# A change to a kernel

A Trainium2 kernel in raw Bass. Each change is traced through the code before it is run; then its result is given, and at the end why.

## The inputs

From the reference program:

~~~python
kernel_name = 'mk_conv_attn_hybrid_d2_conv_nchw128_r2_8d187c'
~~~

The reference program's inputs, by name, type and shape:

~~~text
x: float32 [4, 64, 32, 32]
L0_conv_gamma: float32 [64]
L0_conv_beta: float32 [64]
L0_conv_W_in: float32 [256, 64]
L0_conv_conv_w: float32 [128, 1, 4]
L0_conv_conv_b: float32 [128]
L0_conv_W_x: float32 [36, 128]
L0_conv_W_dt: float32 [128, 4]
L0_conv_b_dt: float32 [128]
L0_conv_A_log: float32 [128, 16]
L0_conv_D_skip: float32 [128]
L0_conv_W_out: float32 [64, 128]
L0_conv_W_p: float32 [64, 64]
L0_conv_b_p: float32 [64]
L0_conv_s1: float32 [1]
L0_conv_s2: float32 [1]
L1_attn_Wq: float32 [64, 64]
L1_attn_Wk: float32 [64, 64]
L1_attn_Wv: float32 [64, 64]
L1_ffn_ffn_w1: float32 [33, 19, 64, 256]
L1_ffn_ffn_b1: float32 [33, 19, 256]
L1_ffn_ffn_w2: float32 [33, 19, 256, 64]
L1_ffn_ffn_b2: float32 [33, 19, 64]
L1_ffn_wq: float32 [33, 19, 64, 64]
L1_ffn_wk: float32 [33, 19, 64, 64]
L1_ffn_wv: float32 [33, 19, 64, 64]
L1_ffn_wo: float32 [33, 19, 64, 64]
L1_ffn_attn_mask: bool [33, 19]
L1_ffn_ffn_mask: bool [33, 19]
~~~

## The kernel

This version passes the check below. Parts that the changes do not touch are left out, as marked.

~~~python
import concourse.bass as bass
from concourse import mybir
from contextlib import ExitStack
FP32 = mybir.dt.float32
BF16 = mybir.dt.bfloat16
I32 = mybir.dt.int32
U32 = mybir.dt.uint32
U8 = mybir.dt.uint8
ALU = mybir.AluOpType
ACT = mybir.ActivationFunctionType
AX = mybir.AxisListType
B, C, L = 4, 64, 1024
DI, NS, DR = 128, 16, 4
NSEQ = 2 * B
NSTEP, NOPS, HID = 33, 19, 256
XW = L + 4
HALF = 512
# ... lines 18 to 20 left out
SCALE = float(C) ** -0.5
IDN, PAIR, CEN, MEAN, CAUS, SELV, IOTA, PERM = 0, 128, 256, 384, 512, 640, 672, 744
CONSTW = PERM + C
MASKW = -(-NSTEP * NOPS // 4)
def atleast(eng, sem, value):
    if not isinstance(value, int) or value > 0:
        eng.wait_ge(sem, value)
# ... lines 28 to 30 left out
class Attention:
    GRP = T2C // 128
    def __init__(self, nc, ctx, w, causal, bufs=None):
        tag = "l1_" if causal else "ex_"
        def sb(name, shape):
            return ctx.enter_context(nc.sbuf_tensor(tag + name, shape, FP32))
        def ps(name, shape):
            return ctx.enter_context(nc.psum_tensor(tag + name, shape, FP32))
        def sem(name):
            return ctx.enter_context(nc.semaphore(tag + name))
# ... lines 41 to 54 left out
        self.turned, self.pts_dve, self.pts_act = sem("turned"), sem("pts_dve"), sem("pts_act")
# ... lines 56 to 58 left out
        for sem, count in counts:
            eng.sem_inc(sem, count)
    def prime_pe(self, pe):
        for sem, count in ((self.q_full, 4), (self.k_full, 4), (self.v_full, 4), (self.s_full, 2 * self.GRP),
                           (self.turned, 4 * self.GRP), (self.o_full, self.GRP)):
            pe.sem_inc(sem, count)
    def prime_act(self, act):
        for sem, count in ((self.q_out, 4), (self.v_act, 2), (self.p_done, 2 * self.GRP), (self.pts_act, 2 * self.GRP), (self.rb_out, self.GRP)):
            act.sem_inc(sem, count)
    def prime_dve(self, dve):
        for sem, count in ((self.k_out, 4), (self.v_dve, 2), (self.nm_done, 2 * self.GRP), (self.pts_dve, 2 * self.GRP),
                           (self.rc_done, self.GRP), (self.o_out, self.GRP)):
# ... lines 71 to 88 left out
        return sum(len(self.halves(v)) for v in range(g)) if self.causal else 2 * g
# ... lines 90 to 103 left out
    def pe_project_v(self, pe, k, src, wv, quads):
        nc = self.nc
        for m in quads:
            atleast(pe, (self.v_dve, self.v_act)[m % 2], 2 * k + m // 2)
            for j in range(4):
                g = 4 * m + j
                last = nc.tensor.matmul((self.ob, self.rb)[m % 2][:, j * 128:(j + 1) * 128],
                                        src[:, g * 128:(g + 1) * 128], wv[:, :], start=True, stop=True)
            last.then_inc(self.v_full, 1)
    def act_project(self, act, k, chunks):
        for c in chunks:
            act.wait_ge(self.q_full, 4 * k + c + 1)
            self.nc.scalar.activation(self.qt[:, c * HALF:(c + 1) * HALF], self.pt[:, 0:HALF], ACT.Copy,
                                      scale=SCALE).then_inc(self.q_out, 1)
# ... lines 118 to 132 left out
    def pe_scores(self, pe, k, g):
# ... lines 134 to 138 left out
        for a in range(0, plain, HALF):
            m = min(HALF, plain - a)
            for r in range(2):
                rows = slice(C * r, C * r + C)
                last = nc.tensor.matmul(self.s[r][:, o + a:o + a + m], self.qt[rows, g * 128:(g + 1) * 128],
# ... lines 144 to 146 left out
        if self.causal:
            for r in range(2):
                rows = slice(C * r, C * r + C)
# ... lines 150 to 154 left out
    def pe_turn(self, pe, k, g, r):
        nc = self.nc
        pe.wait_ge(self.p_done, 2 * (self.GRP * k + g) + r + 1)
        if g == 0 and r == 0 and not self.causal:
            pe.wait_ge(self.q_out, 4 * k + 4)
            pe.wait_ge(self.k_out, 4 * k + 4)
        for h, (a, m) in enumerate(self.halves(g)):
            if r == 0 and not (self.small(g) and self.small(g - 1)):
                atleast(pe, self.pts_act, self.evacs_done(k, g))
            if r == 0 and self.small(g - 1):
                atleast(pe, self.pts_dve, self.evacs_done(k, g))
            if r == 1 and self.small(g):
                atleast(pe, self.pts_act, self.evacs_done(k, g))
            if r == 1 and not self.small(g):
                pe.wait_ge(self.pts_dve, self.evacs_done(k, g) + len(self.halves(g)))
            o = self.turn_start(g, r)
            for j in range(a, a + m, 128):
                last = nc.tensor.transpose(self.pt[:, o + j:o + j + 128], self.p[g % 2][r][:, j:j + 128],
                                           self.w["cst"][:, IDN:IDN + 128])
            last.then_inc(self.turned, 1)
    def pe_values(self, pe, k, g, early=None):
        nc, p, bank = self.nc, g // 8, (self.ob, self.rb)[g % 2]
# ... lines 177 to 191 left out
        for j in range(n):
            for r in range(2):
                last = nc.tensor.matmul(bank[C * r:C * r + C, 0:128], self.vv[:, p * 8 + j, r, :],
# ... lines 195 to 225 left out
    def dve_turned(self, dve, k, g):
        for h, (a, m) in enumerate(self.halves(g)):
            dve.wait_ge(self.turned, self.turns_done(k, g, 0) + h + 1)
            atleast(dve, self.o_full, self.GRP * k + g - 1)
            self.nc.vector.tensor_copy(self.pts[g % 2][0][:, a:a + m], self.pt[:, a:a + m]).then_inc(self.pts_dve, 1)
# ... lines 231 to 270 left out
        bank = (self.ob, self.rb)[g % 2]
# ... lines 272 to 297 left out
def build_all(nc, w, inp, scr, out):
    ctx = ExitStack()
    with ctx:
        def sb(name, shape, dt=FP32):
            return ctx.enter_context(nc.sbuf_tensor(name, shape, dt))
        def ps(name, shape):
# ... lines 304 to 313 stand in the diff
        gate = [gate_all[:, i * L:(i + 1) * L] for i in range(2)]
        dt_all = sb("dt_all", [DI, 2 * L])
        dt = [dt_all[:, i * L:(i + 1) * L] for i in range(2)]
        dtu_all = sb("dtu_all", [DI, 2 * L])
        dtu = [dtu_all[:, i * L:(i + 1) * L] for i in range(2)]
        yg = [sb(f"yg_{i}", [DI, L]) for i in range(2)]
        bcs = [sb(f"bcs_{i}", [128, HALF]) for i in range(2)]
        da = [sb(f"da_{i}", [DI, L]) for i in range(NDA)]
        hh_all = sb("hh_all", [DI, NHH * L])
        hh = [hh_all[:, i * L:(i + 1) * L] for i in range(NHH)]
        hc = [sb(f"hc_{i}", [DI, L]) for i in range(NHC)]
        cc = [sb(f"cc_{i}", [DI, L]) for i in range(NCC)]
# ... lines 326 to 331 stand in the diff
        b_full, dbu_done, da_done, scan_done = sem("b_full"), sem("dbu_done"), sem("da_done"), sem("scan_done")
        pooled_done, hc_done, hc_used = sem("pooled_done"), sem("hc_done"), sem("hc_used")
        y_free, xm_done = sem("y_free"), sem("xm_done")
        px_full = [sem(f"px_full{h}") for h in range(2)]
        px_free = [sem(f"px_free{h}") for h in range(2)]
        u_done, bc_done = sem("u_done"), sem("bc_done")
# ... lines 338 to 343 stand in the diff
        ident, xs = w["cst"][:, IDN:IDN + 128], w["xs"]
        def half(h):
# ... lines 346 to 357 stand in the diff
        def full(s, piece):
            if s == 0:
                return {X: 1, DT: 2, ADD: 3}[piece]
            return 3 + 5 * (s - 1) + outs_before(s - 1) + piece
        def bc_at(s, h):
            return px[h][:, :] if s else pb[1][:, h * HALF:(h + 1) * HALF]
        def full_gate(q):
            return full(q + 1, GATE if q < LAST else X)
        def full_out(b):
            return full(2 * b + 3, ADD) + 1 if b < B - 1 else full_gate(LAST) + 1
        def freed(s):
            return 1 + 2 * (s - 1) + outs_before(s - 1) if s else 0
        def freed_out(b):
            return freed(2 * b + 3) + 2 if b < B - 1 else freed(NSEQ)
        cst = w["cst"]
        nat = gate[1][:, :].rearrange("p (s c) -> p s c", c=128)
        NCA, NCB, NBC, NO, NP_, NQ, NK, NV = range(8)
# ... lines 375 to 380 left out
        sval = sb("sval", [2, 1])
        mixed_done, wp_out = sem("mixed_done"), sem("wp_out")
        a_in, bc0_full = sem("a_in"), [sem(f"bc0_full{h}") for h in range(2)]
        stats, mv = sb("stats", [128, 2, 2, 6]), sb("mv", [128, 2, 2])
        gm, gdev, grs = sb("gm", [128, 2]), sb("gdev", [128, 2]), sb("grs", [128, 2])
        z0, zn = [dbu[p] for p in range(2)], [hh[p] for p in range(2)]
        sq, sd = [dt[1], u2[1]], [dtu[1], yg[1]]
        aff = [[hc[0], hc[1]], [dt[1], dtu[1]]]
# ... lines 389 to 399 stand in the diff
            sem("gsd_done"), sem("grs_done"), sem("z0_done"), sem("dev_done"), sem("sq_done"), sem("var_done"))
        sd_done, rs_done, zn_done, lo_set, hi_set, aff_done = (
            sem("sd_done"), sem("rs_done"), sem("zn_done"), sem("lo_set"), sem("hi_set"), sem("aff_done"))
        xs_in = [sem(f"xs_in{s}") for s in range(NSEQ)]
        late_turned, late_out, wpg_done, wp_full = sem("late_turned"), sem("late_out"), sem("wpg_done"), sem("wp_full")
        sel_done, small_done, skip_set = sem("sel_done"), sem("small_done"), sem("skip_set")
        def xs_at(s):
            return ((s % 2) * B + s // 2) * XW
        xst, vv_at = w["xst"], (B + 2) * XW
# ... lines 409 to 414 left out
        at = Attention(nc, ctx, w, True, bufs)
# ... lines 416 to 450 left out
        wa = [store[:, 128 * i:128 * i + 128] for i in range(4)]
        w1, w2 = store[:, 512:512 + HID], store[:, 768:896].rearrange("p (m c) -> p m c", m=2)
        b1, b2 = store[:, 896:898], store[:, 898:899]
        row, top, idx = store[0:1, 900:932], store[0:1, 932:940], store[0:1, 940:948].bitcast(U32)
        nxt, nxt_i, word = store[0:1, 948:949], store[0:1, 949:950].bitcast(I32), store[0:1, 952:956].bitcast(I32)
        zh = [[[t[:, m * HALF:(m + 1) * HALF] for m in range(2)] for t in pair] for pair in ((hc[1], hc[2]), (cc[2], cc[3]))]
        token = da[2][:, 0:130]
# ... lines 458 to 461 left out
        zeroed, att_loaded, hid_loaded, ffn_loaded = sem("ex_zeroed"), sem("att_loaded"), sem("hid_loaded"), sem("ffn_loaded")
        row_full, pick, word_done, word_read = sem("row_full"), sem("pick"), sem("word_done"), sem("word_read")
        wo_full, h_att, z1_full, zh_act, zh_dve, z2_full, h_ffn = (
# ... lines 465 to 471 stand in the diff
        def run(eng, attend, feed, select=None):
            word_regs = [eng.alloc_register(f"word{i}") for i in range(4)]
# ... lines 474 to 508 left out
        def pe_x(pe, s, h):
            atleast(pe, px_free[h], freed(s))
            if s == 0:
# ... lines 512 to 519 stand in the diff
        def pe_bc(pe, s, h):
            pe.wait_ge(u_done, 2 * s + h + 1)
            if s:
                pe.wait_ge(g_done, 2 * (s - 1) + h + 1)
            else:
                pe.wait_ge(turn_out, len(turns))
            nc.tensor.matmul(bc_at(s, h), w["wbc"][:, :], u2[s % 2][:, half(h)], start=True, stop=True,
                             skip_group_check=True).then_inc(px_full[h] if s else bc0_full[h], 1)
        def pe_dt(pe, s, h):
# ... lines 529 to 534 stand in the diff
            pe.wait_ge(ln_done, 2 * s + h + 1)
            nc.tensor.matmul(px[h][:, :], ident, ex[:, half(h)], start=False, stop=False, skip_group_check=True)
            nc.tensor.matmul(px[h][:, :], ident, rl[:, half(h)], start=False, stop=True,
                             skip_group_check=True).then_inc(px_full[h], 1)
        def pe_gate(pe, q, h):
            if q < LAST:
# ... lines 541 to 553 stand in the diff
                pe.wait_ge(bc_done, 2 * q + 2)
            atleast(pe, scan_done, u - 1)
            for h in range(2):
                last = nc.tensor.matmul(pb[u % 2][:, half(h)], cst[part(h), SELV + n:SELV + n + 1].broadcast_to((C, 128)),
                                        bcs[q % 2][part(h), :], start=True, stop=True)
            last.then_inc(b_full, 1)
        def pe_sum(pe, u):
# ... lines 561 to 564 left out
            for r in range(2):
                if n == 0:
                    atleast(pe, y_free, 2 * (q - 1) + r + 1)
                for t in range(2):
                    last = nc.tensor.matmul(py[part(t), half(r)], ident[part(r), part(r)], hc[u % NHC][part(r), half(t)],
                                            start=(n == 0), stop=(n == NS - 1), skip_group_check=True)
                last.then_inc(hc_used, 1)
        def pe_skip(pe, q):
            for r in range(2):
                for t in range(2):
                    nc.tensor.matmul(py[part(t), half(r)], w["dskd"][part(r), part(r)], u2[q % 2][part(r), half(t)],
                                     start=False, stop=False, skip_group_check=True)
# ... lines 577 to 582 stand in the diff
                for h in range(2):
                    at, rows = (s * B + b) * XW + 3 + h * HALF + h, slice(C * h, C * h + C)
                    to = part(b % 2)
                    nc.tensor.matmul(px[h][to, :], w["skip"][rows, s, to], xs[rows, at:at + HALF], start=(s == 0), stop=False, skip_group_check=True)
        def pe_out_late(pe, b):
            to = part(b % 2)
            for r in range(2):
                pe.wait_ge(y_free, 2 * (2 * b + 1) + r + 1)
                for s in range(2):
                    for t in range(2):
                        last = nc.tensor.matmul(px[t][to, :], w["wo"][part(t), part(r)], yg[s][part(t), half(r)],
                                                start=False, stop=(r == 1 and s == 1), skip_group_check=True)
                        if r == 1 and s == 1:
                            last.then_inc(px_full[t], 1)
# ... lines 597 to 603 left out
        WDT = len(early)
# ... lines 605 to 609 left out
        def pe_turn(pe, n):
            if n == 0:
                pe.wait_ge(scaled, 4)
            if n == 2:
                pe.wait_ge(vec_in, 16 * 6)
            if n == 3:
                pe.wait_ge(act_w_in, 16 * 8)
            if n == WDT + 1:
                pe.wait_ge(mixed_done, 7)
            atleast(pe, turn_out, n - 1)
            if n == WDT:
                pe.wait_ge(turn_out, 4)
                nc.tensor.matmul(turn_at(n), nat_x, wdtT, start=True, stop=True).then_inc(turned, 1)
                return
            src, rows, to, _ = turns[n]
            if n == len(turns) - 1:
                pe.wait_ge(s_spread, 2)
            nc.tensor.transpose(turn_at(n, to.shape), src, cst[0:rows, IDN:IDN + rows]).then_inc(turned, 1)
# ... lines 628 to 630 left out
        def pe_dev(pe, p, h):
            pe.wait_ge(z0_done, 2 * p + h + 1)
            nc.tensor.matmul(dev_at[p][h], cst[:, CEN:CEN + 128], z0[p][:, half(h)], start=True, stop=True).then_inc(dev_done, 1)
# ... lines 634 to 675 left out
        def pe_v(pe, m):
            pe.wait_ge(zq_done, 2 * (m // 2) + 2)
            for j in range(4):
                g = 4 * m + j
                last = nc.tensor.matmul(v_at[m][:, j * 128:(j + 1) * 128], zq[:, g * 128:(g + 1) * 128], w["wv1"][:, :],
# ... lines 681 to 745 left out
        def pe_hidden(pe, k, ka, c):
            pe.wait_ge(h_ffn, NCH * (k - 1) + NCH)
            pe.wait_ge(h_att, NCH * (ka - 1) + c + 1)
            for m, used in ((0, zh_act), (1, zh_dve)):
                for r in range(2):
                    pe.wait_ge(used, 2 * (NCH * k + c) + r - 1)
                    rows = slice(C * r, C * r + C)
# ... lines 753 to 756 left out
        def pe_feed(pe, k, ka, e, n, b):
            pe.wait_ge(hid_loaded, HID_LOADS * k + HID_LOADS)
            pe_hidden(pe, k, ka, 0)
            for c in range(NCH):
# ... lines 761 to 770 left out
                for m, made in ((0, zh_act), (1, zh_dve)):
                    pe.wait_ge(made, 2 * (NCH * k + c) + 2)
                    for r in range(2):
                        last = nc.tensor.matmul(py[C * r:C * r + C, col(c % 2)], w2[:, m, :], zh[c % 2][r][m],
                                                start=(m == 0), stop=(m == 1), skip_group_check=True)
                last.then_inc(z2_full, 1)
# ... lines 777 to 780 left out
        def _(pe):
            ea.prime_pe(pe)
# ... lines 783 to 795 stand in the diff
                pe_turn(pe, n)
            for h in range(2):
                pe_x(pe, 0, h)
            for n in range(WDT + 5, len(turns)):
                pe_turn(pe, n)
# ... lines 801 to 803 left out
                pe_bc(pe, 0, h)
            pe_late(pe)
# ... lines 806 to 811 stand in the diff
            pe.wait_ge(sd_done, 4)
            pe_b(pe, 0)
            for u in range(UNITS):
# ... lines 815 to 837 stand in the diff
                    pe_first_pair(pe, n)
            pe_qk(pe, 0)
            pe_first_pair(pe, NS)
            pe_sum(pe, UNITS - 3)
            pe_qk(pe, 1)
            pe_sum(pe, UNITS - 2)
            pe_scores(pe, 0)
            pe_sum(pe, UNITS - 1)
# ... lines 846 to 932 left out
        def act_one(act, s, h):
            act.wait_ge(d_read, 2 * s + h + 1)
            nc.scalar.activation(ex[:, half(h)], ex[:, half(h)], ACT.Exp, scale=-1.0).then_inc(e_done, 1)
            act.wait_ge(e_done, 2 * s + h + 1)
            nc.scalar.activation(px[h][:, :], ex[:, half(h)], ACT.Identity, bias=w["mone"][:, :], scale=-1.0).then_inc(one_done, 1)
        def act_ln(act, s, h):
            act.wait_ge(lost_done, 2 * s + h + 1)
            nc.scalar.activation(px[h][:, :], px[h][:, :], ACT.Ln, scale=-1.0).then_inc(ln_done, 1)
        def act_dt_out(act, s, h):
            act.wait_ge(px_full[h], full(s, ADD))
            atleast(act, scan_done, NS * (s - 1))
            if s == 1:
                for v in (4, 6):
                    act.wait_ge(xs_in[v], 32)
            nc.scalar.activation(dt[s % 2][:, half(h)], px[h][:, :], ACT.Copy).then_inc(dt_done, 1)
        def act_gate(act, q, h):
            act.wait_ge(px_full[h], full_gate(q))
            atleast(act, y_free, 2 * (q - 2) + h + 1)
            nc.scalar.activation(gate[q % 2][:, half(h)], px[h][:, :], ACT.Silu).then_inc(g_done, 1)
        def act_exp(act, u):
            if u >= UNITS:
                return
            q, n = divmod(u, NS)
            if n == 0:
                act.wait_ge(dt_done, 2 * q + 2)
            if pooled(u):
                if u == 1:
                    act.wait_ge(bc_done, 2)
# ... lines 961 to 972 stand in the diff
            nc.scalar.activation(w["xm2"][r:r + C, at:at + HALF], px[h][r:r + C, :], ACT.Copy).then_inc(xm_done, 1)
            act.wait_ge(xm_done, 2 * b + h + 1)
            act.sem_inc(px_free[h], 1)
# ... lines 976 to 981 left out
        def act_mid_exp(act, call, c):
            act.wait_ge(ln_sd, nth(call, c) + 1)
            nc.scalar.activation(sd_at(c), sd_at(c), ACT.Exp, scale=-0.5).then_inc(ln_rs, 1)
# ... lines 985 to 989 left out
        def act_q(act, c):
            act.wait_ge(at.q_full, c + 1)
            nc.scalar.activation(at.qt[:, col(c)], qk[c][0], ACT.Copy, scale=SCALE).then_inc(at.q_out, 1)
        def act_v(act, m):
            act.wait_ge(at.v_full, m + 1)
            nc.scalar.activation(at.values(m), v_at[m].rearrange("p (g c) -> p g c", c=C), ACT.Copy).then_inc(at.v_act, 1)
# ... lines 996 to 1056 left out
        def _(act):
# ... lines 1058 to 1078 left out
            def group(p):
# ... lines 1080 to 1082 left out
                nc.scalar.activation(grs[:, p:p + 1], gdev[:, p:p + 1], ACT.Exp, scale=-0.5).then_inc(grs_done, 1)
            def raised(h):
                act.wait_ge(zn_done, h + 1)
                if h == 0:
                    act.wait_ge(turn_out, 3)
                    act.wait_ge(pad_set, 1)
                nc.scalar.activation(xs[C:128, 4 + h * HALF:4 + (h + 1) * HALF], zn[0][0:C, half(h)], ACT.Identity,
                                     bias=w["bet"][0:C, :], scale=w["gam"][0:C, :]).then_inc(hi_set, 1)
# ... lines 1091 to 1106 left out
            for piece in (act_dt, act_one, act_bc, act_ln):
                for h in range(2):
# ... lines 1109 to 1114 stand in the diff
            for h in range(2):
                act_dt_out(act, 0, h)
            act.wait_ge(small_done, 1)
# ... lines 1118 to 1144 stand in the diff
                act_q(act, c)
            for r in range(2):
                at.act_exp(act, 0, 0, r)
            for h in range(2):
                act_out(act, B - 1, h)
# ... lines 1150 to 1206 left out
        def dve_dtu(dve, s, h):
            dve.wait_ge(dt_done, 2 * s + h + 1)
            if s >= 2:
                dve.wait_ge(pooled_done, NP * (s - 1))
            if s == 1:
                for v in (5, 7):
                    dve.wait_ge(xs_in[v], 32)
            nc.vector.tensor_tensor(dtu[s % 2][:, half(h)], px[h][:, :], u2[s % 2][:, half(h)], ALU.mult).then_inc(dtu_done, 1)
            dve.wait_ge(dtu_done, 2 * s + h + 1)
            dve.sem_inc(px_free[h], 1)
        def dve_unit(dve, u):
            q, n = divmod(u, NS)
            if n == 0:
                dve.wait_ge(dtu_done, 2 * q + 2)
            if pooled(u):
# ... lines 1222 to 1232 stand in the diff
                                         ALU.mult, ALU.add).then_inc(scan_done, 1)
        def dve_y(dve, q):
            for h in range(2):
                dve.wait_ge(hc_used, 2 * NS * (q + 1) - 1 + h)
# ... lines 1237 to 1239 left out
                nc.vector.tensor_tensor(yg[q % 2][:, half(h)], py[:, half(h)], gate[q % 2][:, half(h)], ALU.mult).then_inc(y_free, 1)
        def dve_turned(dve, n):
            to, by = (w["wdt"][:, :], 1.0) if n == WDT else turns[n][2:]
            dve.wait_ge(turned, n + 1)
            nc.vector.tensor_scalar(to, turn_at(n, to.shape), by, None, ALU.mult).then_inc(turn_out, 1)
        def dve_stats(dve, p):
            dve.wait_ge(x_in[p], 16)
            for h in range(2):
                nc.vector.bn_stats(stats[:, p, h, :], w["xst"][:, p * L + h * HALF:p * L + (h + 1) * HALF]).then_inc(stats_done, 1)
            dve.wait_ge(stats_done, 2 * p + 2)
            nc.vector.bn_aggr(mv[:, p, :], stats[:, p, :, :].rearrange("p h s -> p (h s)")).then_inc(aggr_done, 1)
        def dve_group(dve, p):
            here = slice(p, p + 1)
            dve.wait_ge(pair_done, p + 1)
            nc.vector.tensor_tensor(gdev[:, here], mv[:, p, 0:1], pg[p][:, 0:1], ALU.subtract).then_inc(gn_chain, 1)
            nc.vector.tensor_copy(gm[:, here], pg[p][:, 0:1]).then_inc(gn_chain, 1)
            dve.wait_ge(gn_chain, 3 * p + 1)
            nc.vector.scalar_tensor_tensor(gdev[:, here], gdev[:, here], gdev[:, here], pg[p][:, 1:2], ALU.mult, ALU.add).then_inc(gn_chain, 1)
        def dve_normed(dve, p, h):
            dve.wait_ge(grs_done, p + 1)
            dve.wait_ge(gn_chain, 3 * p + 3)
            at = p * L + h * HALF
            nc.vector.tensor_scalar(z0[p][:, half(h)], w["xst"][:, at:at + HALF], gm[:, p:p + 1], grs[:, p:p + 1],
                                    ALU.subtract, ALU.mult).then_inc(z0_done, 1)
# ... lines 1264 to 1279 left out
        def dve_t1(dve, c):
            dve.wait_ge(ln_rs, nth(IN, c) + 1)
            dve.wait_ge(map_full, c + 1)
            nc.vector.tensor_tensor(mid[c], mid[c], sd_at(c), ALU.mult).then_inc(za_done, 1)
            dve.wait_ge(za_done, c + 1)
            nc.vector.scalar_tensor_tensor(t1[:, col(c)], mid[c], w["bp"][:, :], xst[:, col(c)], ALU.add, ALU.add).then_inc(t1_done, 1)
        def dve_zq(dve, c):
# ... lines 1287 to 1289 left out
            nc.vector.tensor_tensor(zq[:, col(c)], mid[c], sd_at(c), ALU.mult).then_inc(zq_done, 1)
# ... lines 1291 to 1302 left out
        def finish(dve, g):
            here, temp = slice(g * 128, g * 128 + 128), o[:, (g % 8) * 128:(g % 8) * 128 + 128]
# ... lines 1305 to 1311 stand in the diff
                dve.wait_ge(row_full, 1)
                nc.vector.tensor_copy(row[:, 0:NOPS], px[0][0:1, 256:256 + NOPS]).then_inc(pick, 1)
# ... lines 1314 to 1316 left out
        def dve_h(dve, c):
            dve.wait_ge(ln_rs, LN3 + c + 1)
            nc.vector.tensor_tensor(hn[:, col(c)], last_dev[c], last_sd(c), ALU.mult).then_inc(h_att, 1)
# ... lines 1320 to 1383 left out
        @block.vector
        def _(dve):
# ... lines 1386 to 1403 stand in the diff
                dve_zn(dve, 0, h)
                dve_lowered(dve, h)
            for n in range(WDT + 1, WDT + 5):
                dve_turned(dve, n)
            for n in range(WDT + 5, len(turns)):
                dve_turned(dve, n)
# ... lines 1410 to 1413 left out
            nc.vector.tensor_tensor(w["bp"][:, :], w["vcol"][:, 0, 5:6], pb[0][:, 128:129], ALU.add).then_inc(wp_out, 1)
            dve.wait_ge(a_exp, 1)
            nc.vector.tensor_scalar(w["aneg"][:, :], w["aneg"][:, :], -1.0, None, ALU.mult).then_inc(small_done, 1)
# ... lines 1417 to 1422 left out
            for u in range(UNITS):
                q, n = divmod(u, NS)
                if n == LAG and q > 0:
                    dve_y(dve, q - 1)
# ... lines 1427 to 1435 stand in the diff
            for c in range(2):
                dve_k(dve, c)
# ... lines 1438 to 1440 left out
            dve_y(dve, LAST)
            at.dve_turned(dve, 0, 0)
# ... lines 1443 to 1515 left out
        def pool_codes(pool):
            n = NSTEP * NOPS
            for h in range(2):
                pool.wait_ge(px_full[h], full_out(B - 1))
            nc.gpsimd.memset(w["code"][:, n:], 1000.0).then_inc(code_chain, 1)
            pool.wait_ge(mask_in, 32)
            pool.wait_ge(y_free, 2 * NSEQ)
            nc.gpsimd.tensor_copy(flags[:, :, :], mask_words.bitcast(U8).rearrange("a (i b) -> a i b", i=2)[:, :, 0:n]).then_inc(code_chain, 1)
            pool.wait_ge(code_chain, 2)
            nc.gpsimd.tensor_scalar(flags[:, 1, :], flags[:, 1, :], 2.0, None, ALU.mult).then_inc(code_chain, 1)
# ... lines 1526 to 1528 left out
            nc.gpsimd.tensor_scalar(flags[:, 1, :], flags[:, 0, :], 0.0, 1000.0, ALU.is_equal, ALU.mult).then_inc(code_chain, 1)
# ... lines 1530 to 1532 left out
            nc.gpsimd.tensor_tensor(w["code"][:, 0:n].rearrange("a (b o) -> a b o", o=NOPS),
                                    flags[:, 0, :].rearrange("a (b o) -> a b o", o=NOPS),
                                    cst[0:1, IOTA:IOTA + NSTEP].unsqueeze(2).broadcast_to((1, NSTEP, NOPS)), ALU.add).then_inc(code_chain, 1)
        @block.gpsimd
# ... lines 1537 to 1544 stand in the diff
                s = slice(C * r, C * r + C)
                for slot, name in ((NP_, "W_p"), (NQ, "Wq"), (NK, "Wk"), (NV, "Wv")):
                    pool.dma_start(nat[s, slot, s], inp[name]).then_inc(late_in, 16)
            nc.gpsimd.memset(svec, 1.0).then_inc(s_spread, 1)
            nc.gpsimd.memset(xs[:, :].rearrange("p (s t) -> p s t", t=XW)[:, :, 0:4], 0.0).then_inc(pad_set, 1)
# ... lines 1550 to 1552 left out
            for slot, lo, hi in ((0, 3, 2), (1, 1, 0)):
                for part, tap in ((0, lo), (1, hi)):
                    nc.gpsimd.tensor_scalar(nat2[:, slot, C * part:C * part + C].rearrange("p (y x) -> p y x", y=8), shuffled(win[:, 0, :]),
                                            conv_w[:, tap:tap + 1], None, ALU.mult).then_inc(mixed_done, 1)
# ... lines 1557 to 1562 left out
            pool.wait_ge(s_spread, 1)
            nc.gpsimd.tensor_scalar(svec, svec, sval[:, :], None, ALU.mult).then_inc(s_spread, 1)
            pool.wait_ge(cst_in, 16)
            def affine(p, kind):
                if kind and p == 0:
                    pool.wait_ge(turn_out, WDT + 5)
                pool.wait_ge(zn_done, 2 * p + 2)
                nc.gpsimd.tensor_scalar(aff[p][kind][:, :], zn[p][:, :], w["vcol"][:, kind, 3:4], w["vcol"][:, kind, 4:5],
                                        ALU.mult, ALU.add).then_inc(aff_done, 1)
            affine(0, 1)
            affine(0, 0)
            pool.wait_ge(turn_out, len(turns))
            for k in range(2):
                rows = slice(C * k, C * k + C)
                for i, at in ((0, IDN + C * k), (1, PERM)):
                    for r in range(2):
                        nc.gpsimd.tensor_scalar(w["skip"][rows, i, C * r:C * r + C], cst[rows, at:at + C],
                                                w["scol"][rows, i:i + 1], None, ALU.mult).then_inc(skip_set, 1)
                pool.wait_ge(skip_set, 4 * k + 4)
            nc.gpsimd.tensor_scalar(w["dskd"][:, :], cst[:, IDN:IDN + 128], w["dsk"][:, :], None, ALU.mult).then_inc(sel_done, 1)
# ... lines 1583 to 1586 left out
            for u in range(UNITS):
                pool_drive(pool, u + 2)
                pool_hc(pool, u)
# ... lines 1590 to 1596 stand in the diff
                pool_sum(pool, c)
                if c < NCH - 1:
# ... lines 1599 to 1603 left out
        def sp_attend(sp, k, kf, e, n):
            settle(sp, wo_full, NCH * k, passed)
            for i, name in enumerate(("wq", "wk", "wv", "wo")):
                src = inp[name].rearrange("b o i j -> i (b o) j")[:, bass.ds(e, 1), :].rearrange("i a j -> i (a j)")
                for r in range(2):
                    s = slice(C * r, C * r + C)
                    sp.dma_start(wa[i][s, s], src).then_inc(att_loaded, 16)
# ... lines 1611 to 1646 left out
        def _(sp):
# ... lines 1648 to 1659 left out
            def spread(s):
                b, kind = s // 2, s % 2
                p, rows = b // 2, slice(C * (b % 2), C * (b % 2) + C)
# ... lines 1663 to 1705 left out
        at = 0
# ... lines 1707 to 1727 left out
    same = (r[:, None] // C == r[None, :] // C)
# ... lines 1729 to 1753 left out
~~~

## The check

Each version is built for the chip and then run in the instruction-level simulator with its race detector on. The run must end, and the outputs must be finite and agree with the reference within bounds. A version can fail by a data race, a semaphore race, a deadlock, NaN or inf, wrong values, a read of memory that it has not written, or a refusal by the build. The simulator fills memory that was never written with NaN and refuses most reads of bytes that still belong to an earlier tile.

## Change 1, to the kernel above

~~~diff
--- before.py
+++ after.py
@@ -304,10 +304,10 @@
             return ctx.enter_context(nc.psum_tensor(name, shape, FP32))
         def sem(name):
             return ctx.enter_context(nc.semaphore(name))
-        POOLED = (1, 4, 6, 8, 10, 12, 14)
-        NP = len(POOLED)
+        POOLED, CROSSED = ((1, 3, 6, 8, 11, 13), (1, 3, 5, 8, 10, 13)), ((5, 10, 15), (6, 11, 15))
+        NP = len(POOLED[0])
         NHH, NHC, NCC, NDA, NDB, LAG = 4, 3, 4, 3, 2, 3
-        LAST, UNITS, SKIP_AT, AHEAD = NSEQ - 1, NS * NSEQ, 8, 1
+        LAST, UNITS, SKIP_AT = NSEQ - 1, NS * NSEQ, 8
         u2_all = sb("u2_all", [DI, 2 * L])
         u2 = [u2_all[:, i * L:(i + 1) * L] for i in range(2)]
         gate_all = sb("gate_all", [DI, 2 * L])
@@ -326,6 +326,7 @@
         bb = [sb(f"bb_{i}", [DI, L]) for i in range(2 if NP else 0)]
         dbu = [sb(f"dbu_{i}", [DI, L]) for i in range(NDB if NP else 0)]
         ex, rl = sb("ex", [DI, L]), sb("rl", [DI, L])
+        dtu_t, cross, b_t = sb("dtu_t", [128, L]), sb("cross", [128, L]), sb("b_t", [128, 2, L // 128, NS])
         pb = [ps(f"pb_{i}", [DI, L]) for i in range(2)]
         px = [ps(f"px_{h}", [128, HALF]) for h in range(2)]
         py = ps("py", [DI, L])
@@ -338,6 +339,8 @@
         g_done, d_read, e_done, one_done, lost_done, ln_done, dt_done, dtu_done = (
             sem("g_done"), sem("d_read"), sem("e_done"), sem("one_done"), sem("lost_done"),
             sem("ln_done"), sem("dt_done"), sem("dtu_done"))
+        dtu_turned, dtu_t_done, b_turned, b_t_done = sem("dtu_turned"), sem("dtu_t_done"), sem("b_turned"), sem("b_t_done")
+        cross_done, cross_full = sem("cross_done"), sem("cross_full")
         scr_in = sem("scr_in")
         c_in = [sem(f"c_in{i}") for i in range(NCC)]
         bb_in = [sem(f"bb_in{i}") for i in range(2)]
@@ -346,12 +349,24 @@
             return slice(h * HALF, (h + 1) * HALF)
         def part(r):
             return slice(C * r, C * r + C)
+        def shifted(q):
+            return 1 if q == 0 or (q % 2 and q < LAST) else 0
         def pooled(u):
-            return u % NS in POOLED
+            return u % NS in POOLED[shifted(u // NS)]
         def pool_count(u):
-            return NP * (u // NS) + sum(1 for n in POOLED if n < u % NS)
+            return NP * (u // NS) + sum(1 for n in POOLED[shifted(u // NS)] if n < u % NS)
+        def crossed(u):
+            return u % NS in CROSSED[shifted(u // NS)]
+        def cross_count(u):
+            return len(CROSSED[0]) * (u // NS) + sum(1 for n in CROSSED[shifted(u // NS)] if n < u % NS)
+        def cross_step(u):
+            return u - (3 if u % NS == NS - 1 and shifted(u // NS) else 2)
+        def da_count(u):
+            return u - pool_count(u)
         def own_count(u):
-            return u - pool_count(u)
+            return da_count(u) - cross_count(u)
+        def block_at(j):
+            return slice(128 * j, 128 * j + 128)
         def outs_before(q):
             return max(0, (q - 1) // 2)
         X, GATE, BC, DT, ADD = range(1, 6)
@@ -389,11 +404,11 @@
         dev_at = [[t[:, h * HALF:(h + 1) * HALF] for h in range(2)] for t in (pb[0], py)]
         var_at = [[px[h][:, :] for h in range(2)], [pb[0][:, h * HALF:(h + 1) * HALF] for h in range(2)]]
         pg = [dev_at[p][0][:, 0:2] for p in range(2)]
-        ones_set, pad_set, nat_set = sem("ones_set"), sem("pad_set"), sem("nat_set")
+        ones_set, pad_set = sem("ones_set"), sem("pad_set")
         cst_in, win_in, vec_in, act_w_in, late_in, s_in = (
             sem("cst_in"), sem("win_in"), sem("vec_in"), sem("act_w_in"), sem("late_in"), sem("s_in"))
         x_in = [sem(f"x_in{p}") for p in range(2)]
-        scaled, turned, turn_out, s_spread, vec_used = sem("scaled"), sem("turned"), sem("turn_out"), sem("s_spread"), sem("vec_used")
+        scaled, turned, turn_out, s_spread = sem("scaled"), sem("turned"), sem("turn_out"), sem("s_spread")
         a_exp, stats_done, aggr_done, pair_done, gn_chain = (
             sem("a_exp"), sem("stats_done"), sem("aggr_done"), sem("pair_done"), sem("gn_chain"))
         gsd_done, grs_done, z0_done, dev_done, sq_done, var_done = (
@@ -465,7 +480,7 @@
             sem("wo_full"), sem("h_att"), sem("z1_full"), sem("zh_act"), sem("zh_dve"), sem("z2_full"), sem("h_ffn"))
         fin_done, fin_last, first_stored, stored, passed = (
             sem("fin_done"), sem("fin_last"), sem("first_stored"), sem("stored"), sem("passed"))
-        token_done, token_set = sem("token_done"), sem("token_set")
+        token_done = sem("token_done")
         ATT_LOADS, HID_LOADS, FFN_LOADS = 8 * 16, 3 * 16, 3 * 16
         RUNS = (4, 3, 3)
         PICK = 9
@@ -512,8 +527,10 @@
                 pe.wait_ge(lo_set, h + 1)
                 pe.wait_ge(hi_set, h + 1)
                 pe.wait_ge(rs_done, h + 1)
-            elif h == 0:
-                pe.wait_ge(xs_in[s], 32)
+            else:
+                if h == 0:
+                    pe.wait_ge(xs_in[s], 32)
+                pe.wait_ge(dtu_t_done, 2 * (s - 1) + h + 1)
             at = xs_at(s) + h * HALF
             nc.tensor.matmul(px[h][:, :], w["wca"][:, s % 2, :], xs[:, at + 3:at + 3 + HALF], start=True, stop=False)
             nc.tensor.matmul(px[h][:, :], w["wcb"][:, s % 2, :], xs[:, at + 1:at + 1 + HALF], start=False, stop=True).then_inc(px_full[h], 1)
@@ -529,6 +546,8 @@
             pe.wait_ge(u_done, 2 * s + h + 1)
             if s:
                 pe.wait_ge(px_free[h], freed(s) + 1)
+                if h == 1:
+                    pe.wait_ge(b_t_done, s + 1)
             nc.tensor.matmul(px[h][:, :], w["wdt"][:, :], u2[s % 2][:, half(h)], start=True, stop=False,
                              skip_group_check=True).then_inc(px_full[h], 1)
         def pe_dt_add(pe, s, h):
@@ -541,13 +560,40 @@
                 pe.wait_ge(u_done, 2 * (q + 1) + h + 1)
             else:
                 pe.wait_ge(px_free[h], freed(NSEQ))
+                pe.wait_ge(dtu_t_done, 2 * q + h + 1)
             rows = part(h)
             for t in range(2):
                 at = xs_at(q) + t * HALF + 3 + h
                 last = nc.tensor.matmul(px[h][part(t), :], w["wg"][rows, q % 2, rows], xs[rows, at:at + HALF], start=True, stop=True)
             last.then_inc(px_full[h], 1)
+        def b_turned_at(s):
+            return (px[1] if s else pb[1])[:, 0:256].rearrange("p (j r) -> p j r", r=32)
+        def pe_b_t(pe, s):
+            if s:
+                pe.wait_ge(px_free[1], freed(s) + 1)
+            else:
+                pe.wait_ge(bc_done, 2)
+            for j in range(8):
+                rows = slice(C * (j // 4), C * (j // 4) + 32)
+                last = nc.tensor.transpose(b_turned_at(s)[:, j, :], bcs[s % 2][rows, block_at(j % 4)], cst[rows, IDN + rows.start:IDN + rows.stop])
+            last.then_inc(b_turned, 1)
+        def pe_dtu_t(pe, s):
+            for h in range(2):
+                pe.wait_ge(px_free[h], freed(s) + 2 if s else 1)
+                for j in range(4):
+                    last = nc.tensor.transpose(px[h][:, block_at(j)], dtu[s % 2][:, block_at(4 * h + j)], ident)
+                last.then_inc(dtu_turned, 1)
+        def pe_cross(pe, u):
+            atleast(pe, scan_done, u - 1)
+            pe.wait_ge(cross_done, cross_count(u) + 1)
+            for j in range(8):
+                last = nc.tensor.transpose(pb[u % 2][:, block_at(j)], cross[:, block_at(j)], ident)
+            last.then_inc(cross_full, 1)
         def pe_b(pe, u):
             if u >= UNITS or pooled(u):
+                return
+            if crossed(u):
+                pe_cross(pe, u)
                 return
             q, n = divmod(u, NS)
             if n == 0:
@@ -577,6 +623,8 @@
         def pe_out_early(pe, b):
             for h in range(2):
                 pe.wait_ge(px_free[h], freed_out(b))
+                if b < B - 1:
+                    pe.wait_ge(dtu_t_done, 2 * (2 * b + 3) + h + 1)
                 if b == B - 1:
                     pe.wait_ge(g_done, 2 * LAST + h + 1)
             for s in range(2):
@@ -783,13 +831,15 @@
             ea.prime(pe, (wo_full, NCH), (z1_full, 4 * NCH), (z2_full, NCH))
             pe.wait_ge(cst_in, 16)
             pe_pair(pe, 0)
-            for n in range(WDT + 1):
+            for h in range(2):
+                pe_dev(pe, 0, h)
+            for n in range(2):
                 pe_turn(pe, n)
-            for h in range(2):
-                pe_dev(pe, 0, h)
             pe_pair(pe, 1)
             for h in range(2):
                 pe_var(pe, 0, h)
+            for n in range(2, WDT + 1):
+                pe_turn(pe, n)
             for h in range(2):
                 pe_dev(pe, 1, h)
             for n in range(WDT + 1, WDT + 5):
@@ -806,6 +856,7 @@
             pe_wp(pe)
             for h in range(2):
                 pe_var(pe, 1, h)
+            pe_b_t(pe, 0)
             for h in range(2):
                 pe_dt_add(pe, 0, h)
             pe.wait_ge(sel_done, 1)
@@ -815,23 +866,28 @@
                 q, n = divmod(u, NS)
                 pe_b(pe, u + 1)
                 pe_sum(pe, u - LAG)
+                o = shifted(q)
+                if u == 0:
+                    pe_dtu_t(pe, 0)
                 for h in range(2):
                     if q < LAST:
-                        if n == 0:
+                        if n == o:
                             pe_x(pe, q + 1, h)
-                        if n == 3:
+                        if n == 3 + o:
                             pe_bc(pe, q + 1, h)
-                        if n == 5:
+                        if n == 5 + o and h == 0:
+                            pe_b_t(pe, q + 1)
+                        if n == 5 + h + o:
                             pe_dt(pe, q + 1, h)
-                        if n == 8 + h:
+                        if n == 10 + h + o:
                             pe_dt_add(pe, q + 1, h)
-                    if n == 1:
+                        if n == 13 + o and h == 0:
+                            pe_dtu_t(pe, q + 1)
+                    if n == 1 + o:
                         pe_gate(pe, q, h)
-                    if q % 2 == 0 and q > 0:
-                        if n == 13 and h == 0:
-                            pe_out_early(pe, q // 2 - 1)
-                        if n == 14 and h == 0:
-                            pe_out_late(pe, q // 2 - 1)
+                    if q % 2 == 0 and q > 0 and n == 15 and h == 0:
+                        pe_out_early(pe, q // 2 - 1)
+                        pe_out_late(pe, q // 2 - 1)
                     if n == 5 and h == 0:
                         pe_skip(pe, q)
                 if q == LAST:
@@ -961,12 +1017,27 @@
                 atleast(act, scan_done, u - 1)
                 to = pb[u % 2]
             else:
-                k = own_count(u)
+                k = da_count(u)
                 if k >= NDA:
-                    behind = next(v for v in range(u - NDA, -1, -1) if not pooled(v) and own_count(v) == k - NDA)
+                    behind = next(v for v in range(u - NDA, -1, -1) if not pooled(v) and da_count(v) == k - NDA)
                     act.wait_ge(scan_done, behind + 1)
                 to = da[k % NDA]
             nc.scalar.activation(to[:, :], dt[q % 2][:, :], ACT.Exp, scale=w["aneg"][:, n:n + 1]).then_inc(da_done, 1)
+        def act_dtu_t(act, s):
+            for h in range(2):
+                act.wait_ge(dtu_turned, 2 * s + h + 1)
+                nc.scalar.activation(dtu_t[:, half(h)], px[h][:, :], ACT.Copy).then_inc(dtu_t_done, 1)
+        def act_b_t(act, s):
+            act.wait_ge(b_turned, s + 1)
+            nc.scalar.activation(b_t[:, s % 2, :, :], b_turned_at(s)[:, :, 0:NS], ACT.Copy).then_inc(b_t_done, 1)
+        def act_cross(act, u):
+            q, n = divmod(u, NS)
+            act.wait_ge(b_t_done, q + 1)
+            act.wait_ge(dtu_t_done, 2 * q + 2)
+            atleast(act, cross_full, cross_count(u))
+            for j in range(8):
+                last = nc.scalar.activation(cross[:, block_at(j)], dtu_t[:, block_at(j)], ACT.Copy, scale=b_t[:, q % 2, j, n:n + 1])
+            last.then_inc(cross_done, 1)
         def act_out(act, b, h):
             act.wait_ge(px_full[h], full_out(b))
             r, at = C * (b % 2), (b // 2) * L + h * HALF
@@ -1109,6 +1180,7 @@
                     piece(act, 0, h)
             for h in range(2):
                 log(1, h)
+            act_b_t(act, 0)
             act.preload_act_table_set("exp_and_others")
             for h in range(2):
                 inverse(1, h)
@@ -1118,27 +1190,37 @@
             act_exp(act, 0)
             for u in range(UNITS):
                 q, n = divmod(u, NS)
-                if u == 0 or n != AHEAD + 1:
+                o = shifted(q)
+                if n != 2 + o:
                     act_exp(act, u + 1)
-                if n == AHEAD:
+                if n == 1 + o:
                     act_exp(act, u + 2)
+                if u == 0:
+                    act_dtu_t(act, 0)
                 for h in range(2):
+                    if q % 2 and q > 1 and n == 0:
+                        act_out(act, q // 2 - 1, h)
                     if q < LAST:
-                        if n == 1:
+                        if n == 1 + o:
                             act_x(act, q + 1, h)
-                        if n == 4:
+                        if n == 4 + o:
                             act_bc(act, q + 1, h)
-                        if n == 6 + h:
+                        if n == 6 + o and h == 0:
+                            act_b_t(act, q + 1)
+                        if n == 6 + h + o:
                             act_dt(act, q + 1, h)
                             act_one(act, q + 1, h)
-                        if n == 8:
+                        if n == 9 + o:
                             act_ln(act, q + 1, h)
-                        if n == 9 + h:
+                        if n == 11 + h + o:
                             act_dt_out(act, q + 1, h)
-                    if n == 2:
+                        if n == 14 + o and h == 0:
+                            act_dtu_t(act, q + 1)
+                    if n == 2 + o:
                         act_gate(act, q, h)
-                    if q % 2 == 0 and q > 0 and n == 15:
-                        act_out(act, q // 2 - 1, h)
+                for v in range(u + 2, u + 4):
+                    if v < UNITS and crossed(v) and cross_step(v) == u:
+                        act_cross(act, v)
                 if q == LAST:
                     act_first_pair(act, n)
             for c in range(2):
@@ -1222,11 +1304,14 @@
                 dve.wait_ge(pooled_done, pool_count(u) + 1)
                 decay, drive = pb[u % 2], dbu[pool_count(u) % NDB]
             else:
-                k = own_count(u)
-                dve.wait_ge(b_full, k + 1)
-                nc.vector.tensor_tensor(pb[u % 2][:, :], pb[u % 2][:, :], dtu[q % 2][:, :], ALU.mult).then_inc(dbu_done, 1)
-                dve.wait_ge(dbu_done, k + 1)
-                decay, drive = da[k % NDA], pb[u % 2]
+                if crossed(u):
+                    dve.wait_ge(cross_full, cross_count(u) + 1)
+                else:
+                    k = own_count(u)
+                    dve.wait_ge(b_full, k + 1)
+                    nc.vector.tensor_tensor(pb[u % 2][:, :], pb[u % 2][:, :], dtu[q % 2][:, :], ALU.mult).then_inc(dbu_done, 1)
+                    dve.wait_ge(dbu_done, k + 1)
+                decay, drive = da[da_count(u) % NDA], pb[u % 2]
             dve.wait_ge(da_done, u + 1)
             atleast(dve, hc_done, u - NHH + 1)
             nc.vector.tensor_tensor_scan(hh[u % NHH][:, :], decay[:, :], drive[:, :], 0.0,
@@ -1305,7 +1390,7 @@
             if g == 6:
                 dve.wait_ge(at.rb_out, g + 1)
                 dve.wait_ge(token_done, 3)
-                dve.wait_ge(token_set, 1)
+                dve.wait_ge(zeroed, len(wa) + 1)
                 nc.vector.tensor_tensor(token[:, 0:1], px[0][:, 256:257], token[:, 129:130], ALU.mult).then_inc(token_done, 1)
             if g == 8:
                 dve.wait_ge(at.rb_out, g + 1)
@@ -1386,18 +1471,20 @@
             ea.prime_dve(dve)
             ea.prime(dve, (h_ffn, NCH), (zh_dve, 2 * NCH))
             dve_stats(dve, 0)
+            dve_group(dve, 0)
+            for h in range(2):
+                dve_normed(dve, 0, h)
             dve.wait_ge(win_in, 16 * 3)
             for slot, lo, hi in ((NCA, 3, 2), (NCB, 1, 0)):
                 for part, tap in ((0, lo), (1, hi)):
                     nc.vector.tensor_scalar(nat[:, slot, C * part:C * part + C], win[:, 0, :],
                                             conv_w[:, tap:tap + 1], None, ALU.mult).then_inc(scaled, 1)
-            dve_group(dve, 0)
             dve_stats(dve, 1)
-            for h in range(2):
-                dve_normed(dve, 0, h)
-            for n in range(WDT + 1):
+            for n in range(2):
                 dve_turned(dve, n)
             dve_group(dve, 1)
+            for n in range(2, WDT + 1):
+                dve_turned(dve, n)
             for h in range(2):
                 dve_normed(dve, 1, h)
             for h in range(2):
@@ -1427,9 +1514,9 @@
                 dve_unit(dve, u)
                 for h in range(2):
                     if q < LAST:
-                        if n == 7 + h:
+                        if n == 7 + h + shifted(q):
                             dve_lost(dve, q + 1, h)
-                        if n == 9 + h:
+                        if n == 11 + h + shifted(q):
                             dve_dtu(dve, q + 1, h)
                 if q == LAST:
                     dve_first_pair(dve, n)
@@ -1537,8 +1624,8 @@
         def _(pool):
             nc.gpsimd.memset(w["eps"][:, :], EPS).then_inc(ones_set, 1)
             nc.gpsimd.memset(w["mone"][:, :], -1.0).then_inc(ones_set, 1)
-            nc.gpsimd.memset(nat[:, NP_:NV + 1, :], 0.0).then_inc(nat_set, 1)
-            pool.wait_ge(nat_set, 1)
+            nc.gpsimd.memset(nat[:, NP_:NV + 1, :], 0.0).then_inc(ones_set, 1)
+            pool.wait_ge(ones_set, 3)
             for i, name in ((0, "s1"), (1, "s2")):
                 pool.dma_start(sval[i:i + 1, :], inp[name].rearrange("(a c) -> a c", a=1)).then_inc(s_in, 16)
             for r in range(2):
@@ -1590,7 +1677,7 @@
             pool.wait_ge(hc_used, 2 * UNITS)
             for t in wa:
                 nc.gpsimd.memset(t, 0.0).then_inc(zeroed, 1)
-            nc.gpsimd.memset(token[:, 0:128], 0.0).then_inc(token_set, 1)
+            nc.gpsimd.memset(token[:, 0:128], 0.0).then_inc(zeroed, 1)
             pool_codes(pool)
             for c in range(NCH):
                 pool.wait_ge(h_att, c + 1)
~~~

### Trace

1. Hunks in order.
- POOLED becomes two tuples, CROSSED is new, NP goes 7 to 6, AHEAD goes.
- New SBUF tensors `dtu_t`, `cross` [128, 1024], `b_t` [128, 2, 8, 16].
- Six new semaphores: `dtu_turned`, `dtu_t_done`, `b_turned`, `b_t_done`, `cross_done`, `cross_full`.
- Helpers `shifted`, `crossed`, `cross_count`, `cross_step`, `da_count`, `block_at`.
- `nat_set`, `vec_used`, `token_set` go.
- `pe_x`, `pe_gate`, `pe_out_early` gain `dtu_t_done` waits; `pe_dt` gains `b_t_done` for h = 1.
- New `pe_b_t` (px[1] or pb[1]), `pe_dtu_t` (px), `pe_cross` (pb).
- PE prologue reordered; PE, ACT and DVE schedules moved by `shifted`.
- New `act_dtu_t`, `act_b_t`, `act_cross`; `act_exp` indexes `da` by `da_count`.
- `dve_unit` skips the multiply for crossed units; DVE prologue reordered.
- The token wait moves to `zeroed`; the `nat` memset counts on `ones_set`.

2. Space. SBUF grows by 4096 + 4096 + 1024 = 9216 bytes per partition. The allocations of `w` and `Attention` are left out, so the total cannot be formed. Semaphores grow by a net three.

3. Layout of `b_t`. `pe_b` reads `bcs[part(h), :]` for half h, selecting row n, so B row n of half h sits at partition 64h + n, given that `SELV + n` is a one-hot column; the constant's builder is left out. `pe_b_t` transposes rows 64·(j//4) to +32, block j%4, into [128, 32]: time 128j + p, state r. `act_cross` scales `dtu_t` block j (time on partitions) by `b_t[:, q%2, j, n]`, and `pe_cross` turns it back into pb. The product equals `dtu * B[n]`. All operands are fp32, with PE writing PSUM only.

4. Row tiles in `pe_b_t`. For j = 0..3 `rows` is 0:32; for j = 4..7 it is 64:96. The output `b_turned_at(s)[:, j, :]` is columns 32j..32j+32 of `[:, 0:256]`, 1024 bytes, all in the first 2 KiB bank, on all 128 partitions. The Trainium skill, TensorE: Matmul & The Clock Gate, states that the row tile is set by the start partition of the operands and that matmuls in different row groups run concurrently. So j = 3 is row tile 0 and j = 4 is row tile 64. Is a wait placed between them? The loop has only `last.then_inc(b_turned, 1)` after j = 7; none.

5. Does that matter? The Trainium skill, PSUM — Partial Sum Buffer, states that different row tiles cannot write the same bank at once, that software must synchronise them, and that such writes into one bank and quadrant raise the collision error at four or more columns. Here 32 columns go to all four quadrants from both tiles. The surrounding code keeps row tiles apart: `pe_b` sends `part(h)` to `half(h)`, a separate bank; `pe_sum` sends row r to `half(r)`; `pe_gate` sends rows `part(h)` to px[h]; `pe_out_late` sends `part(t)` to px[t]. `pe_b_t` breaks that pattern. It runs first as `pe_b_t(pe, 0)` in the prologue on pb[1] bank 0, on every run: a PSUM bank conflict between j = 0..3 and j = 4..7.

6. Other users of pb[1] at s = 0. `pe_b_t` waits `bc_done >= 2`, after ACT has read both `bc_at(0, h)`. The next writer is `act_exp(1)` (pooled, `to = pb[1]`), on ACT after `act_b_t(0)`, which reads bank 0. Its waits: `bc_done >= 2`, and `atleast(scan_done, 0)`, which is void. Between them `act_dt_out(0)` waits ADD, which PE issues after `pe_b_t`, but no ACT wait names `b_t_done` before `act_exp(1)`. This is a same-engine write after read on a FIFO queue; possible, less sure than step 5.

7. px rotation, q = 0 (o = 1). `pe_dtu_t(0)` at u = 0 waits `px_free[h] >= 1`, raised by `dve_dtu` after `dtu_done`; `dve_dtu` itself waited `dt_done`, so ACT's read is finished too. `act_dtu_t(0)` follows `act_exp(1)` with no dependence on later PE work. `pe_x(1)` at n = 1 waits `dtu_t_done >= h+1`. Closed.

8. `pe_b_t(s)` for s ≥ 1 waits `px_free[1] >= freed(s)+1`, the release after `act_bc`; the body of `act_bc` is left out. At n = 5+o, h = 0, PE runs `pe_b_t`, then `pe_dt(h=0)`. ACT runs `act_bc` both halves at n = 4+o, before `act_b_t` at 6+o. `pe_dt(h=1)` at 6+o waits `b_t_done >= s+1`. No cycle appears.

9. Output projection. `pe_out_early(0)` now runs at q = 2, n = 15, waiting `dtu_t_done >= 7+h`, which `act_dtu_t(3)` gives at q = 2, n = 14 (o = 0). `freed_out(0) = freed(3)+2 = 1+4+0+2 = 7`. `act_out(0)` runs at q = 3, n = 0. `pe_x(4)` at q = 3, n = 1 waits `freed(4) = 1+6+1 = 8`, which includes that release. `shifted(3) = 1` provides the slack. For q = 7, o = 0: `pe_gate(7)` at n = 1 waits `freed(8) = 1+14+3 = 18`, with `act_out(2)` at n = 0 supplying the third out release. Consistent.

10. `cross` and `dtu_t` reuse. Shifted q: crossed 6, 11, 15 with steps 4, 9, 12; unshifted: 5, 10, 15 with steps 3, 8, 13. `act_dtu_t(q+1)` overwrites `dtu_t` at n = 14+o, after the last `act_cross` on the same engine. It waits `dtu_turned` from `pe_dtu_t` at 13+o. For o = 0 PE runs `pe_b(u+1)` for n = 14 first, then `pe_dtu_t`; `pe_cross(15)` with its `cross_done` wait comes only at n = 14. So no semaphore orders the read in `act_cross` before this write; again same-engine write after read. `act_cross` waits `cross_full >= cross_count(u)` before rewriting `cross`; closed. `pe_cross` waits `scan_done >= u-1`, freeing pb[u%2].

11. Counts. Per sequence 6 pooled, 3 crossed, 7 own. `da_count` counts 10, `own_count` 7; `b_full` and `dbu_done` follow `own_count`. `range(u+2, u+4)` holds v = step+2 and step+3, including n = 15 from steps 12 and 13. `act_exp` skips at n = 2+o and doubles at 1+o, so every unit is issued once in order. The removed `u == 0` clause is moot since o = 1 at q = 0. `pool_drive` is left out.

12. Merged semaphores. `ones_set` gets three increments from Pool in order; its other waiters are left out. `zeroed >= len(wa)+1 = 5` matches four memsets plus the token memset.

13. Prologue order. PE: pair 0, dev 0, turns 0–1, pair 1, var 0, turns 2..WDT. DVE: stats 0, group 0, normed 0, scaled, stats 1, turned 0–1, group 1, turned 2.. . Each wait of PE on DVE or of DVE on PE is met by an earlier item of the other engine. `turn_at` is left out, so its overlap with `var_at[0]` cannot be judged.

14. Weighing. No deadlock or count error was found. The conflict of step 5 occurs on every run, in the prologue, and ranks first. The same-engine hazards of steps 6 and 10 come later and fall in the same class. An SBUF refusal cannot be excluded from the printed lines. The forecast is a data race, a PSUM bank conflict in `pe_b_t`.

Verdict before the run: it fails with a data race (chance of passing: 22 in 100).

### Result

The version failed with a data race.

~~~text
PsumBankConflict: PSUM bank conflict (core 0): PE WRITE(pb_1) and the earlier PE WRITE(pb_1) both use PSUM bank 2, partitions 0-31, and nothing orders them: the earlier instruction is PE instruction #41 and engine PE is only synchronized with PE instructions through #35. PSUM collision: two Tensor Engine matmuls from different row tiles (stationary operands at SBUF partitions 0 and 64, tiling mode 32x128) write the same PSUM bank quadrant (partitions 0-127 and 0-127) without ordering. The PE array runs different row tiles of one tiling mode concurrently; on trn2 this is NRT error 1004 (PSUM_COLLISION) at 4 or more fp32 columns per matmul and silently wrong sums at 1-2 columns.
Prior Instruction I-150 :  PE Matmult out=[dt.float32@pb_1_set+96:[[1024, 128], [1, 32]]] in=[dt.float32@w_cst_set:[[808, 32], [1, 32]], dt.float32@bcs_0_set+384:[[512, 32], [1, 128]]] start_tensor_calc=True stop_tensor_calc=True is_transpose=True tile_size=(32, 128) tile_position=(0, 0) 
Current Instruction I-151 :  PE Matmult out=[dt.float32@pb_1_set+128:[[1024, 128], [1, 32]]] in=[dt.float32@w_cst_set+51776:[[808, 32], [1, 32]], dt.float32@bcs_0_set+32768:[[512, 32], [1, 128]]] start_tensor_calc=True stop_tensor_calc=True is_transpose=True tile_size=(32, 128) tile_position=(64, 0) 
~~~

## Trying a fix

Steps 4 and 5 found it: I-150 is `pe_b_t(pe, 0)` at j = 3 (partition 0, `pb_1_set+96`), I-151 is j = 4 (partition 64, `+128`), both in bank 2. A completion wait must separate them; `px[1]`, used later, has no second bank.

~~~diff
--- before.py
+++ after.py
@@ -575,7 +575,10 @@
                 pe.wait_ge(bc_done, 2)
             for j in range(8):
+                if j == 4:
+                    pe.wait_ge(b_turned, 2 * s + 1)
                 rows = slice(C * (j // 4), C * (j // 4) + 32)
                 last = nc.tensor.transpose(b_turned_at(s)[:, j, :], bcs[s % 2][rows, block_at(j % 4)], cst[rows, IDN + rows.start:IDN + rows.stop])
-            last.then_inc(b_turned, 1)
+                if j % 4 == 3:
+                    last.then_inc(b_turned, 1)
         def pe_dtu_t(pe, s):
             for h in range(2):
@@ -1029,5 +1032,5 @@
                 nc.scalar.activation(dtu_t[:, half(h)], px[h][:, :], ACT.Copy).then_inc(dtu_t_done, 1)
         def act_b_t(act, s):
-            act.wait_ge(b_turned, s + 1)
+            act.wait_ge(b_turned, 2 * s + 2)
             nc.scalar.activation(b_t[:, s % 2, :, :], b_turned_at(s)[:, :, 0:NS], ACT.Copy).then_inc(b_t_done, 1)
         def act_cross(act, u):
~~~

The j = 3 transpose now increments `b_turned`, and PE waits for `2 * s + 1` before j = 4, so the row tiles no longer overlap. Each call adds two, hence ACT's `2 * s + 2`; no other printed wait names the semaphore, and the second increment follows PE's wait. No space is added. Later faults may have been hidden: reuse of `px`, `dtu_t` and `cross`, or left-out counts. A pass is somewhat more likely than not. Chance of passing: 66 in 100.

The patched version failed with a data race.

~~~text
RaceCondition: Single-core race (core 0)
WRITE(dtu_t) without proper synchronization with prior op READ(dtu_t) which is Activation instruction #220, but this WRITE is only synchronized with Activation instructions through #216.
Prior Instruction I-4197 : ACT Activation wait:S[cross_full]>=8 out=[dt.float32@cross_set:[[1024, 128], [1, 128]]] in=[dt.float32@dtu_t_set:[[1024, 128], [1, 128]], 0, dt.float32@b_t_set+15:[[256, 128], [1, 1]], 0] func=ActivationFunctionType.Copy 
Current Instruction I-4208 : ACT Activation wait:S[dtu_turned]>=7 out=[dt.float32@dtu_t_set:[[1024, 128], [1, 512]]] in=[dt.float32@px_0_set:[[512, 128], [1, 512]], 0, 1, 0] func=ActivationFunctionType.Copy  update:S[dtu_t_done]++1
~~~

### A second try, on top of the first

The first fault is gone; another it hid now shows. `cross_full>=8` and `b_t_set+15` place I-4197 in `act_cross(47)`, q = 2, n = 15, j = 0; `dtu_turned>=7` makes I-4208 `act_dtu_t(3)`, h = 0. ACT #220 is the read; the write is synchronized through #216. Step 10 suspected this pair. With o = 0, ACT issues the cross at n = 13 and the write at n = 14, but PE issues `pe_dtu_t(3)` at n = 13, before `pe_cross(47)` waits for `cross_done`. So `dtu_turned` carries no order after the read. With o = 1, `pe_b(u + 1)` runs that cross first at n = 14. The change's new schedule set it off. ACT must wait for all 3 * s earlier crosses; waiting in `act_dtu_t` leaves the schedule alone. `b_t` and `cross` are ordered through PE.

~~~diff
--- before.py
+++ after.py
@@ -1028,4 +1028,5 @@
             nc.scalar.activation(to[:, :], dt[q % 2][:, :], ACT.Exp, scale=w["aneg"][:, n:n + 1]).then_inc(da_done, 1)
         def act_dtu_t(act, s):
+            atleast(act, cross_done, len(CROSSED[0]) * s)
             for h in range(2):
                 act.wait_ge(dtu_turned, 2 * s + h + 1)
~~~

Each sequence gives three `cross_done` increments, and ACT has issued all three before `act_dtu_t` of the next, at n = 13 against 14 or 12 against 15, so the count 3 * s is met without later work. The last of the eight activations carries the increment and comes after the read at j = 0. No deadlock or space cost appears. A fault in the later sequences, the output projection or the attention tail may still be hidden. Chance of passing: 77 in 100.

The patched version passed the check.

The run confirms the two waits together, not on a chip. Both faults are cured: the first wait orders the two row tiles in `pe_b_t`, and the second puts the write of `dtu_t` after the reads in `act_cross`. Two claims go too far: "A completion wait must separate them" (128-row transposes with `ident` use one row tile) and "ACT must wait" (issuing `pe_dtu_t` after that `pe_cross` orders the write through PE). The second alternative was not run.

## Why change 1 failed

The rule that decides the first fault, from the Trainium skill, PSUM — Partial Sum Buffer: different row tiles may not write one bank at the same time, and software must order them. These lines are new; the older loops such as `pe_b` give each row tile its own bank.

The second fault falls under the check's rule for one engine: a write over bytes that an earlier compute instruction of that engine read needs a completion that it waited for, directly or through another engine, or an explicit drain. Issue order alone did not satisfy it.

The first fault is one that a chip would meet: for four or more fp32 columns per matmul that page reports error 1004, and each transpose here writes 32 (not run on a chip).

The trace in hindsight. Steps 4 and 5 decided the first failure. The build reached the simulator, so the space doubt of step 2 is settled.

Step 10 foresaw the second and argued it for o = 0, where it occurs. With o = 1, which step 10 did not work out, PE issues the last cross before `pe_dtu_t`, which orders the write.

Step 6's hazard needed no new wait. It is closed by `act.wait_ge(dt_done, 2 * q + 2)` in `act_exp(0)`, since `act_dt_out` follows `act_b_t(0)` on ACT; step 6 missed that wait, and step 14 still counts the hazard.

Step 11 gives a wrong reason for the removed `u == 0` clause. At u = 0, n is 0, which differs from 2 + o whatever o is, so the clause had no effect before the change either.

Steps 2, 3, 8, 11, 12 and 13 rested partly on left-out lines.

To carry over. When a change adds a loop of TensorE matmuls or transposes whose operands start at different partitions, work out the row tile and the PSUM bank of each trip. Two row tiles of one tiling mode that write the same PSUM bank quadrant need a wait or an explicit drain between them; separate banks or a full 128-row form avoid the conflict. When a change adds a reused buffer or moves a schedule, check also that each write over the buffer is ordered after its last read: where both are compute instructions, by a completion that was waited for, directly or through another engine, or, where they are of one engine, by an explicit drain; for these, being on the same engine is not enough.
